# A change to a kernel

A Trainium2 kernel in raw Bass. Each change is traced through the code before it is run; then its result is given, and at the end why.

## The inputs

From the reference program:

~~~python
kernel_name = 'mk_pixart_resid_d1_seqx_r8_b65e8d'
~~~

The reference program's inputs, by name, type and shape:

~~~text
x: float32 [4, 512, 128]
ctx_1024: float32 [4, 77, 128]
condB_tau: float32 [4]
fside_BxS2_0: float32 [4, 77]
L0_xcond_Wq: float32 [128, 128]
L0_xcond_bq: float32 [128]
L0_xcond_Wk: float32 [128, 128]
L0_xcond_bk: float32 [128]
L0_xcond_Wv: float32 [128, 128]
L0_xcond_bv: float32 [128]
L0_xcond_Wo: float32 [128, 128]
L0_xcond_bo: float32 [128]
L0_ffn_expert_sel: float32 [64, 128]
L0_ffn_keys: float32 [64, 128, 128]
L0_ffn_values: float32 [64, 128, 128]
~~~

## The kernel

This version passes the check below. Parts that the changes do not touch are left out, as marked.

~~~python
from contextlib import ExitStack
import concourse.bass as bass
from concourse import mybir
F32 = mybir.dt.float32
BF16 = mybir.dt.bfloat16
F32R = mybir.dt.float32r
I32 = mybir.dt.int32
U32 = mybir.dt.uint32
ALU = mybir.AluOpType
ACT = mybir.ActivationFunctionType
AX = mybir.AxisListType
P = 128
B, L, D = 4, 512, 128
S = 77
H, E = 16, 8
HG = 4
NG = H // HG
R = HG * S
TR = R - 2 * P
RP = 2 * P + P // 2
NU = NG * 2 + NG // 2
HR = HG * E
T = L // P
NT = B * T
NE, TOPK = 64, 4
GROUPS = 2
BG = B // GROUPS
TG = T * BG
CAP = TG * TOPK + NE
CH = 4
NCH = GROUPS * CAP // CH
UN = 4
SCALE = 1.0 / float(E) ** 0.5
EPS = 1e-5
ZW = 4
def block_kernel(nc, x, ctx_in, tau, fside, Wq, bq, Wk, bk, Wv, bv, Wo, bo, esel, keys, values, out, xs, ys):
    xf = x.rearrange("b l d -> (b l) d")
    of = out.rearrange("b l d -> (b l) d")
    with ExitStack() as stack:
        def sb(name, shape, dt=F32):
            return stack.enter_context(nc.sbuf_tensor(name, shape, dt))
        def sem(name):
            return stack.enter_context(nc.semaphore(name))
        x_sb = sb("x_sb", [P, NT, D])
        x1_sb = x_sb
        xn2_sb = sb("xn2_sb", [P, NT, D])
# ... lines 47 to 56 left out
        vt = sb("vt", [P, B, 3, D])
        Vb = sb("Vb", [P, NU, 4, HR])
        ident = sb("ident", [P, P])
        identb = sb("identb", [P, P], BF16)
        onesf = sb("onesf", [P, P])
        onesb = sb("onesb", [P, P], BF16)
        tri = sb("tri", [P, P], BF16)
# ... lines 64 to 78 left out
        jcol = sb("jcol", [P, 1])
        gbase = sb("gbase", [P, 1])
# ... lines 81 to 88 left out
        xnT = sb("xnT", [P, L])
        qf = xnT
        qh = sb("qh", [P, L], F32R)
        ql = sb("ql", [P, L], F32R)
        qs = [sb(f"qs{k}", [P, NG, L], F32R) for k in range(BG)]
        Ks = [sb(f"Ks{k}", [P, NG, R], F32R) for k in range(BG)]
        KsT = [sb(f"KsT{k}", [P, NG, P], F32R) for k in range(BG)]
        mx = [sb(f"mx{k}", [P, T, H]) for k in range(BG)]
        negm = sb("negm", [P, T * NG, HR], BF16)
        PT = [sb(f"PT{k}", [P, NU, L]) for k in range(BG)]
        rden = sb("rden", [P, L])
        aT = sb("aT", [P, L])
        st2 = sb("st2", [P, T, 6])
# ... lines 102 to 109 left out
        tidf = sb("tidf", [P, T, 8])
        rgate = sb("rgate", [P, T, TOPK])
        gates = sb("gates", [P, NT * TOPK])
        OH = sb("OH", [P, TG, TOPK, NE])
        ctxT = OH[:].rearrange("p t k e -> p (t k e)")[:, 0:B * RP].rearrange("p (b r) -> p b r", b=B)
        mask = sb("mask", [P, TG, NE], BF16)
        cnt_i = sb("cnt_i", [P, NE], I32)
        cnt_t = sb("cnt_t", [P, NE], I32)
        ntile = sb("ntile", [P, NE])
        incl = sb("incl", [P, NE])
        excl = sb("excl", [P, NE])
        sbase = sb("sbase", [P, NE])
        pos = xnT[:].rearrange("p (t e) -> p t e", e=NE)
        slotf = sb("slotf", [P, TG * TOPK])
        slots = sb("slots", [P, NT * TOPK], I32)
        lecmp = sb("lecmp", [P, NE])
        ej = sb("ej", [P, 1])
        etab = sb("etab", [1, GROUPS * CAP], I32)
        pt0 = PT[0][:].rearrange("p v l -> p (v l)")
        pt1 = PT[1][:].rearrange("p v l -> p (v l)")
        o = 0
# ... lines 131 to 138 left out
        tau_rep, delta_bc, dl, d3 = [pt1[:, o + j * B * S:o + (j + 1) * B * S] for j in range(4)]
        wkS = pt1[:, o + 5 * B * S:o + 5 * B * S + NG * 3 * HR].rearrange("p (g r c) -> p g r c", g=NG, r=3)
        dh = pt1[:, o + 4 * B * S:o + 5 * B * S].bitcast(F32R)
        gb = pt0[:, 0:TG * TOPK * D].rearrange("p (j d) -> p j d", d=D)
        room = [pt1[:, j * CH * P:(j + 1) * CH * P] for j in range(NU)] + [pt0[:, j * CH * P:(j + 1) * CH * P] for j in range(NU - 2, NU)]
        xg = [room[k].rearrange("p (a d) -> p a d", a=CH) for k in range(UN)]
        xT, hr, hT, yb = room[4:6], room[6:8], room[8:10], room[10:12]
        ot = [xn1[:, k, :] for k in range(2)]
        psA = stack.enter_context(nc.psum_tensor("psA", [P, NG, 512], F32))
        psB = [stack.enter_context(nc.psum_tensor(f"psB{k}", [P, 512], F32)) for k in range(2)]
        psO = stack.enter_context(nc.psum_tensor("psO", [P, 512], F32))
        psM = stack.enter_context(nc.psum_tensor("psM", [P, 512], F32))
        mTp = psO[:, 0:256].bitcast(BF16)
        x0_in, x_in, w_in, k_in, v_in = sem("x0_in"), sem("x_in"), sem("w_in"), sem("k_in"), sem("v_in")
        zeroed = [sem(f"zeroed{g}") for g in range(GROUPS)]
        scattered = [sem(f"scattered{g}") for g in range(GROUPS)]
        ones_set = sem("ones_set")
        zero_set = sem("zero_set")
        ctxT_zeroed = sem("ctxT_zeroed")
        kb_zeroed = sem("kb_zeroed")
# ... lines 159 to 190 left out
        vb_set = sem("vb_set")
# ... lines 192 to 221 left out
        b_ps = sem("b_ps")
# ... lines 223 to 225 left out
        o_sb = sem("o_sb")
# ... lines 227 to 231 left out
        xn2_done = sem("xn2_done")
# ... lines 233 to 243 left out
        mask_done = sem("mask_done")
        route_ps = sem("route_ps")
        cnt_done = sem("cnt_done")
# ... lines 247 to 251 left out
        pos_done = sem("pos_done")
        prod_done = sem("prod_done")
        slotf_done = sem("slotf_done")
        slots_done = sem("slots_done")
        ej_done = sem("ej_done")
        ejT_ps = sem("ejT_ps")
        etab_done = sem("etab_done")
        step_done = sem("step_done")
# ... lines 260 to 267 left out
        acc_done = sem("acc_done")
        xg_in = [sem(f"xg_in{k}") for k in range(UN)]
        y_out = [sem(f"y_out{k}") for k in range(2)]
        gb_in = [sem(f"gb_in{k}") for k in range(TG)]
        o_out = [sem(f"o_out{k}") for k in range(2)]
        NSMALL = 14
        def at(m, d=0):
            return m[0] + (m[1] + d)
        block = stack.enter_context(nc.Block())
        def load_rows(sp, m, k):
            sp.dma_start(xg[k], xs[bass.ds(at(m) * (CH * P), CH * P), :].rearrange("(a p) d -> p a d", p=P)
                         ).then_inc(xg_in[k], 16)
        def store_rows(sp, m, k):
            sp.wait_ge(g_y_sb, at(m, 1))
            sp.dma_start(ys[bass.ds(at(m) * (CH * P), CH * P), :].rearrange("(a p) d -> p a d", p=P),
                         yb[k].rearrange("p (a d) -> p a d", a=CH)).then_inc(y_out[k], 16)
        @block.sync
        def _(sp):
            xv = xf.rearrange("(t p) d -> p t d", p=P)
            sp.dma_start(x_sb[:, 0:T], xv[:, 0:T]).then_inc(x0_in, 16)
            for j, w in enumerate((Wq, Wk, Wv, Wo)):
                sp.dma_start(w_nat[:, j], w).then_inc(w_in, 16)
            sp.dma_start(ctx_nat, ctx_in.rearrange("b s d -> s b d")).then_inc(w_in, 16)
            sp.dma_start(x_sb[:, T:NT], xv[:, T:NT]).then_inc(x_in, 16)
            sp.wait_ge(zero_set, 1)
            zr = P * ZW
            half = GROUPS * CAP * P // GROUPS // zr
            for j in range(half):
                sp.dma_start(xs[j * zr:(j + 1) * zr, :].rearrange("(p r) d -> p (r d)", p=P), zero[:]).then_inc(zeroed[0], 16)
            sp.dma_start(keys_sb[:], keys.rearrange("e d k -> d e k")).then_inc(k_in, 16)
            sp.dma_start(vals_sb[:], values.rearrange("e k v -> k e v")).then_inc(v_in, 16)
            for j in range(half, GROUPS * half):
                sp.dma_start(xs[j * zr:(j + 1) * zr, :].rearrange("(p r) d -> p (r d)", p=P), zero[:]).then_inc(zeroed[1], 16)
            per = NCH // GROUPS
            sp.wait_ge(o_ps, 2 * B)
            for g in range(GROUPS):
                sp.wait_ge(scattered[g], 16 * TG * TOPK)
                if g == 0:
                    for k in range(UN):
                        load_rows(sp, (0, k), k)
                    lo = 0
                else:
                    for k in range(UN):
                        m = g * per - UN + k
                        sp.wait_ge(g_xT_ps, m + 1)
                        load_rows(sp, (0, m + UN), k)
                        store_rows(sp, (0, m), k % 2)
                    lo = g * per
                hi = (g + 1) * per - UN
                with sp.Fori(lo // UN, hi // UN) as r:
                    for k in range(UN):
                        sp.wait_ge(g_xT_ps, r * UN + (k + 1))
                        load_rows(sp, (r * UN, k + UN), k)
                        store_rows(sp, (r * UN, k), k % 2)
            for k in range(UN):
                store_rows(sp, (0, NCH - UN + k), k % 2)
            with sp.Fori(0, NT // 2) as r:
                t0 = r * 2
                for k in range(2):
                    sp.wait_ge(acc_done, t0 * TOPK + (k + 1) * TOPK)
                    sp.dma_start(of[bass.ds((t0 + k) * P, P), :], ot[k]).then_inc(o_out[k], 16)
            for k in range(2):
                sp.wait_ge(o_out[k], 16 * NT // 2)
        @block.gpsimd
        def _(pool):
# ... lines 333 to 367 left out
            eye = ident[:].rearrange("p (g c) -> p g () c", g=NG)
            g.tensor_copy(selq[:, :, 0:2, :], eye.broadcast_to([P, NG, 2, HR])).then_inc(selq_set, 1)
            g.tensor_copy(selq[:, :, 4:5, :], eye).then_inc(selq_set, 1)
            for k in range(BG):
                g.memset(KsT[k][:].bitcast(F32), 0.0).then_inc(kb_zeroed, 1)
            g.memset(negm[:], 0.0).then_inc(negm_zeroed, 1)
            pool.wait_ge(negm_zeroed, 1)
# ... lines 375 to 390 left out
            def spread_keys(n, k):
                pool.wait_ge(k3_set, 1)
                pool.wait_ge(delta_set, 1)
                pool.wait_ge(hmask_set, 2)
                if n >= BG:
                    pool.wait_ge(b_ps, NU * (n - BG + 1))
                for gi in range(NG):
                    g.tensor_tensor(Ks[k][:, gi, 0:R].rearrange("p (h s) -> p h s", h=HG),
                                    K3[:, gi, n:n + 1, :].bitcast(F32).broadcast_to([P, HG, S]),
                                    hmask[:].rearrange("p h -> p h ()").broadcast_to([P, HG, S]), ALU.mult)
                for a in range(2):
                    ins = g.tensor_tensor(KsT[k][:].rearrange("p (b a) c -> p a b c", a=2)[:, a, :, 64 * a:64 * a + TR],
                                          K3[:].rearrange("p (b a) n s -> p a b n s", a=2)[:, a, :, n, S - TR:S].bitcast(F32),
                                          hmask[:, HG - 1:HG].rearrange("p h -> p h ()").broadcast_to([P, NG // 2, TR]),
                                          ALU.mult)
                ins.then_inc(kb_ready, 1)
            def rstd(n, ve, rs, eps, done):
                pool.wait_ge(eps, n + 1)
                g.tensor_tensor(rs[:], ve[:], mhalf[:], ALU.pow).then_inc(done, 1)
            def add_bo(n):
                pool.wait_ge(xn1_ready, n + 1)
                pool.wait_ge(w_in, 16 * NSMALL)
                g.tensor_tensor(x_sb[:, n * T:(n + 1) * T, :], x_sb[:, n * T:(n + 1) * T, :],
                                bo_bc[:].rearrange("p d -> p () d").broadcast_to([P, T, D]), ALU.add
                                ).then_inc(xb_ready, 1)
            scatters = []
            def scatter(count):
                for _ in range(min(count, len(scatters))):
                    j = scatters.pop(0)
                    g.indirect_dma_start(out=xs[:, :], out_offset=bass.IndirectOffsetOnAxis(ap=slots[:, j:j + 1], axis=0),
                                         in_=xn2_sb[:, j // TOPK, :], in_offset=None).then_inc(scattered[j // (TG * TOPK)], 16)
            def spread_values(b):
                pool.wait_ge(vt_sb, b + 1)
                if b:
                    pool.wait_ge(o_ps, 2 * b)
                for p in range(NG // 2):
                    for a in range(2):
                        cols = slice((2 * p + a) * HR, (2 * p + a + 1) * HR)
                        v0, tail = 5 * p + 2 * a, 5 * p + 4
                        g.tensor_tensor(Vb[:, v0:v0 + 2, a, :].rearrange("p c (h e) -> p c h e", h=HG),
                                        vt[:, b, 0:2, cols].rearrange("p c (h e) -> p c h e", h=HG),
                                        vmask[:, 0:2, :].rearrange("p c h -> p c h ()").broadcast_to([P, 2, HG, E]),
                                        ALU.mult)
                        ins = g.tensor_tensor(Vb[:, tail:tail + 1, a, :].rearrange("p c (h e) -> p c h e", h=HG),
                                              vt[:, b, 2:3, cols].rearrange("p c (h e) -> p c h e", h=HG),
                                              vmask[:, 2 + a:3 + a, :].rearrange("p c h -> p c h ()"
                                                                                 ).broadcast_to([P, 1, HG, E]), ALU.mult)
                ins.then_inc(vb_set, 1)
# ... lines 439 to 444 left out
            spread_keys(1, 1)
            add_bo(1)
            for n in range(B + 2):
                if BG <= n + 1 < B:
                    spread_keys(n + 1, (n + 1) % 2)
                if 2 <= n <= B:
                    spread_values(n - 1)
                if n >= 2:
                    rstd(n - 2, ve2, rs2, ve2_done, ln2_rstd)
                scatter(12 if n == B else len(scatters))
                if n + 2 < B:
                    rstd(n + 2, ve1, rs1, ve_done, ln1_rstd)
                if n + 2 < B:
                    add_bo(n + 2)
                if n >= BG + 1 and (n - 1) % BG == 0:
                    i = (n - 1) // BG - 1
                    pool.wait_ge(slots_done, i + 1)
                    pool.wait_ge(xn2_done, BG * (i + 1))
                    pool.wait_ge(zeroed[i], 16 * CAP // ZW)
                    scatters += [i * TG * TOPK + j for j in range(TG * TOPK)]
            scatter(len(scatters))
            for j in range(NT * TOPK):
                if j % (TG * TOPK) == 0:
                    grp = j // (TG * TOPK)
                    for k in range(2):
                        pool.wait_ge(y_out[k], 16 * NCH // 2 // GROUPS * (grp + 1))
                if j >= TG * TOPK:
                    pool.wait_ge(acc_done, j - TG * TOPK + 1)
                g.indirect_dma_start(out=gb[:, j % (TG * TOPK), :], out_offset=None, in_=ys[0:(grp + 1) * CAP * P, :],
                                     in_offset=bass.IndirectOffsetOnAxis(ap=slots[:, j:j + 1], axis=0)
                                     ).then_inc(gb_in[j // TOPK % TG], 16)
        @block.scalar
        def _(act):
            a = nc.scalar
# ... lines 479 to 508 left out
            def copy_shifts(n, k):
                act.wait_ge(mT_ps, n + 1)
                for gi in range(NG):
                    a.copy(qs[k][3 * HR:P, gi, :], mTp[gi * HR:(gi + 1) * HR, :]).then_inc(mT_sb, 1)
            def exps(n, k, v0, v1):
                for v in range(v0, v1):
                    act.wait_ge(b_ps, NU * n + v + 1)
                    a.activation(PT[k][:, v, :], psB[v % 2][:], ACT.Exp, scale=SCALE).then_inc(exp_done, 1)
# ... lines 517 to 523 left out
            def copy_xn2T(n, k):
                act.wait_ge(xn2T_ps, n + 1)
                a.copy(xn2T[:], psM[:]).then_inc(xn2T_sb, 1)
# ... lines 527 to 578 left out
            def copy_gxT(m, k):
                act.wait_ge(g_xT_ps, at(m, 1))
                a.copy(xT[k], psA[:, k, :]).then_inc(g_xT_sb, 1)
            def copy_ghT(m, k):
                act.wait_ge(g_hT_ps, at(m, 1))
                a.copy(hT[k], psB[k][:]).then_inc(g_hT_sb, 1)
# ... lines 585 to 593 left out
        def _(dve):
# ... lines 595 to 614 left out
            def ln_stats(n, src, st, stats):
                for t in range(T):
                    ins = v.bn_stats(st[:, t, :], src(n, t))
                ins.then_inc(stats, 1)
# ... lines 619 to 631 left out
            def x_tile(n, t):
                return x_sb[:, bass.ds(n * T + t, 1), :].rearrange("p a d -> p (a d)")
            def x1_tile(n, t):
                return x1_sb[:, bass.ds(n * T + t, 1), :].rearrange("p a d -> p (a d)")
            def norm1_stats(n):
                dve.wait_ge(x_in if n else x0_in, 16)
                ln_stats(n, x_tile, st1, ln1_stats)
                ln_aggr(n, st1, mv1, ve1, ln1_stats, ln1_aggr, ve_done)
            def norm1_apply(n):
                if n:
                    dve.wait_ge(xnT_ps, n)
                ln_apply(n, x_tile, xn1, mv1, rs1, ln1_aggr, ln1_rstd, xn1_ready)
# ... lines 644 to 665 left out
            def normalise(n):
                dve.wait_ge(o_sb, 4 * n + 4)
                v.reciprocal(rden[:], rden[:]).then_inc(rden_done, 1)
                dve.wait_ge(rden_done, n + 1)
                v.tensor_tensor(aT[:], aT[:], rden[:], ALU.mult).then_inc(att_done, 1)
# ... lines 671 to 680 left out
            def norm2_apply(n):
                ln_apply(n, x1_tile, xn2_sb[:, n * T:(n + 1) * T], mv2, rs2, ln2_aggr, ln2_rstd, xn2_done)
            def choose(n):
                dve.wait_ge(ex_done, n + 1)
                v.tensor_scalar(wv[:], ex[:], -1.0, -1.0, ALU.mult, ALU.add).then_inc(w_done, 1)
                dve.wait_ge(w_done, n + 1)
                for t in range(T):
                    ins = v.max(top[:, t, :], wv[:, t, :])
                ins.then_inc(top_done, 1)
                dve.wait_ge(top_done, n + 1)
                for t in range(T):
                    ins = v.max_index(tidx[:, t, :], top[:, t, :], wv[:, t, :])
                ins.then_inc(idx_done, 1)
                v.reciprocal(rgate[:], top[:, :, 0:TOPK]).then_inc(rgate_done, 1)
                dve.wait_ge(idx_done, n + 1)
                v.tensor_copy(tidf[:], tidx[:]).then_inc(tidf_done, 1)
                dve.wait_ge(tidf_done, n + 1)
                t0 = n % BG * T
                v.tensor_tensor(OH[:, t0:t0 + T], iota_e[:].rearrange("p e -> p () () e").broadcast_to([P, T, TOPK, NE]),
                                tidf[:, :, 0:TOPK].rearrange("p t k -> p t k ()").broadcast_to([P, T, TOPK, NE]),
                                ALU.is_equal).then_inc(oh_done, 1)
                dve.wait_ge(oh_done, n + 1)
                with nc.allow_low_precision(reason="sums of 0 and 1, at most 1: exact"):
                    v.tensor_reduce(mask[:, t0:t0 + T, :], OH[:, t0:t0 + T].rearrange("p t k e -> p t e k"), AX.X,
                                    ALU.add).then_inc(mask_done, 1)
                dve.wait_ge(rgate_done, n + 1)
                v.tensor_scalar(gates[:, bass.ds(n * (T * TOPK), T * TOPK)], rgate[:].rearrange("p t k -> p (t k)"),
                                -1.0, None, ALU.mult).then_inc(gates_done, 1)
            def route(i):
                dve.wait_ge(route_ps, i + 1)
                v.tensor_scalar(cnt_i[:], psA[:, 1, 0:NE], float(P - 1), None, ALU.add).then_inc(cnt_done, 1)
                dve.wait_ge(cnt_done, i + 1)
                v.tensor_scalar(cnt_t[:], cnt_i[:], 7, None, ALU.logical_shift_right).then_inc(shift_done, 1)
                dve.wait_ge(shift_done, i + 1)
                v.tensor_copy(ntile[:], cnt_t[:]).then_inc(ntile_done, 1)
                dve.wait_ge(ntile_done, i + 1)
                v.tensor_tensor_scan(incl[:], ntile[:], zeros64[:], gbase[:, 0:1], ALU.add, ALU.add).then_inc(incl_done, 1)
                dve.wait_ge(incl_done, i + 1)
                v.tensor_tensor(excl[:], incl[:], ntile[:], ALU.subtract).then_inc(excl_done, 1)
                dve.wait_ge(excl_done, i + 1)
                v.tensor_scalar(sbase[:], excl[:], float(P), None, ALU.mult).then_inc(base_done, 1)
                dve.wait_ge(base_done, i + 1)
                v.tensor_tensor(pos, psA[:, 0, :].rearrange("p (t e) -> p t e", t=TG),
                                sbase[:].rearrange("p e -> p () e").broadcast_to([P, TG, NE]), ALU.add
                                ).then_inc(pos_done, 1)
                dve.wait_ge(pos_done, i + 1)
                v.tensor_tensor(OH[:], OH[:], pos.rearrange("p t e -> p t () e").broadcast_to([P, TG, TOPK, NE]),
                                ALU.mult).then_inc(prod_done, 1)
                dve.wait_ge(prod_done, i + 1)
                v.tensor_reduce(slotf[:], OH[:].rearrange("p t k e -> p (t k) e"), AX.X, ALU.add).then_inc(slotf_done, 1)
                dve.wait_ge(slotf_done, i + 1)
                v.tensor_copy(slots[:, bass.ds(i * (TG * TOPK), TG * TOPK)], slotf[:]).then_inc(slots_done, 1)
                v.tensor_scalar(lecmp[0:CAP, :], incl[0:CAP, :], jcol[0:CAP, 0:1], 0.0, ALU.is_le, ALU.add,
                                accum_out=ej[0:CAP, :]).then_inc(ej_done, 1)
                dve.wait_ge(ej_done, i + 1)
                v.tensor_scalar(jcol[:], jcol[:], float(CAP), None, ALU.add).then_inc(step_done, 1)
                v.tensor_scalar(gbase[:], gbase[:], float(CAP), None, ALU.add).then_inc(step_done, 1)
            def tile_experts(i):
                dve.wait_ge(ejT_ps, i + 1)
                dve.wait_ge(step_done, 2 * i + 2)
                v.tensor_scalar(etab[0:1, bass.ds(i * CAP, CAP)], psA[0:1, 2, 0:CAP], float(NE - 1), None,
                                ALU.min).then_inc(etab_done, 1)
            norm1_stats(0)
            norm1_apply(0)
            dve.wait_ge(w_in, 16 * NSMALL)
# ... lines 746 to 786 left out
            for n in range(B + 2):
# ... lines 788 to 812 left out
                    choose(n - 2)
                if 1 <= n <= B:
                    normalise(n - 1)
                if n >= BG + 1 and (n - 1) % BG == 0:
                    route((n - 1) // BG - 1)
                    tile_experts((n - 1) // BG - 1)
            def relu_hidden(m, k):
                dve.wait_ge(g_h_ps, at(m, 1))
                v.tensor_scalar(hr[k], psA[:, 2 + k, :], 0.0, None, ALU.max).then_inc(g_h_sb, 1)
            def copy_out(m, k, stored):
                dve.wait_ge(g_y_ps, at(m, 1))
                if stored is not None:
                    dve.wait_ge(y_out[k], stored)
                v.tensor_copy(yb[k], (psO, psM)[k][:]).then_inc(g_y_sb, 1)
# ... lines 827 to 835 left out
            relu_hidden((0, NCH - 1), (NCH - 1) % 2)
            copy_out((0, NCH - 2), 0, (NCH - 2) * 8)
            copy_out((0, NCH - 1), 1, (NCH - 2) * 8)
            for i in range(GROUPS):
                for t in range(TG):
                    dve.wait_ge(gb_in[t], (i + 1) * (16 * TOPK))
                    if i or t >= 2:
                        dve.wait_ge(o_out[t % 2], i * (16 * TG // 2) + 16 * (t // 2))
                    for c in range(TOPK):
                        j = i * (TG * TOPK) + (t * TOPK + c)
                        if c:
                            dve.wait_ge(acc_done, j)
                        prev = ot[t % 2] if c else x1_sb[:, bass.ds(i * TG + t, 1), :].rearrange("p a d -> p (a d)")
                        v.scalar_tensor_tensor(out=ot[t % 2], in0=gb[:, t * TOPK + c, :], scalar=gates[:, bass.ds(j, 1)],
                                               in1=prev, op0=ALU.mult, op1=ALU.add).then_inc(acc_done, 1)
        @block.tensor
        def _(pe):
            t_ = nc.tensor
# ... lines 854 to 880 left out
            def turn_xn1(n):
                pe.wait_ge(xn1_ready, n + 1)
                if n:
                    pe.wait_ge(max_done, 2 * T * n)
                transposes(xn1, psA[:, NG - 1, :], xnT_ps)
            def project_q(n):
                pe.wait_ge(xnT_sb, n + 1)
                t_.matmul(psA[:, 2, :], wT[:, 0, :], xnT[:], start=True, stop=True).then_inc(q_ps, 1)
# ... lines 889 to 894 left out
            def scores_for_max(n, k, u):
                t, p = u // 2, u % 2
                if u == 0:
                    pe.wait_ge(kb_ready, n + 1)
                if u < 2:
                    pe.wait_ge(stack_sb, NG * n + 2 * p + 2)
                else:
                    pe.wait_ge(max_done, 2 * T * n + u - 1)
                for gi in range(2 * p, 2 * p + 2):
                    ins = t_.matmul(psA[:, gi, 0:R], qs[k][:, gi, t * P:(t + 1) * P], Ks[k][:, gi, 0:R],
                                    start=True, stop=True)
                ins.then_inc(a_ps, 1)
# ... lines 907 to 927 left out
            def attend(n, k, v):
                p, j = v // 5, v % 5
                if v == 0:
                    pe.wait_ge(exp_done, NU * (n + 1))
                    pe.wait_ge(vb_set, n + 1)
                if v == 5:
                    pe.wait_ge(o_sb, 4 * n + 2)
                ins = t_.matmul(psO[:], Vb[:, v].rearrange("p r c -> p (r c)"), PT[k][:, v, :],
                                start=(j == 0), stop=(j == 4))
                if j == 4:
                    ins.then_inc(o_ps, 1)
# ... lines 939 to 949 left out
            def logits(n):
                pe.wait_ge(xn2T_sb, n + 1)
                for t in range(T):
                    ins = t_.matmul(psM[:, t * NE:(t + 1) * NE], xn2T[:, t * P:(t + 1) * P], selT[:], start=True, stop=True)
                ins.then_inc(lg_ps, 1)
            def count(i):
                pe.wait_ge(mask_done, BG * (i + 1))
                po = psA[:, 0, :].rearrange("p (t e) -> p t e", e=NE)
                t_.matmul(po, tri[:], mask[:], start=True, stop=False)
                for t in range(TG - 1):
                    t_.matmul(po[:, t + 1:TG, :], onesb[:], mask[:, t:t + 1, :].broadcast_to([P, TG - 1 - t, NE]),
                              start=False, stop=(t == TG - 2))
                for t in range(TG):
                    ins = t_.matmul(psA[:, 1, 0:NE], onesb[:], mask[:, t, :], start=(t == 0), stop=(t == TG - 1))
                ins.then_inc(route_ps, 1)
            def turn_table(i):
                pe.wait_ge(ej_done, i + 1)
                t_.matmul(psA[0:1, 2, 0:CAP], ej[0:CAP, 0:1], ident[0:CAP, 0:CAP], start=True, stop=True
                          ).then_inc(ejT_ps, 1)
            pe.wait_ge(kTf_set, NG)
            turn_xn1(0)
            pe.wait_ge(wT_sb, 1)
# ... lines 972 to 981 left out
                scores_for_max(0, 0, u)
            pe.wait_ge(identb_set, 1)
            pe.wait_ge(vt_sb, B)
            pe.wait_ge(kb_zeroed, BG)
            pe.wait_ge(selT_sb, 1)
            pe.wait_ge(tri_set, 1)
            pe.wait_ge(den_set, 2 * NG)
            for n in range(B + 2):
# ... lines 990 to 1021 left out
                        logits(n - 2)
                    if 1 <= n <= B:
                        attend(n - 1, 1 - k, 2 + u)
                if n >= BG + 1 and (n - 1) % BG == 0:
                    count((n - 1) // BG - 1)
                    turn_table((n - 1) // BG - 1)
            def numbers(m, chunks):
                _, vals = nc.values_load_multi_w_load_instructions(
                    etab[0:1, bass.ds(at(m) * CH, chunks * CH)], engines=(mybir.EngineType.PE,), min_val=0, max_val=NE - 1,
                    skip_runtime_bounds_check_because="the table's values are capped where it is written")
                return [vals[c * CH:(c + 1) * CH] for c in range(chunks)]
            def turn_rows(m, k, arrived):
                pe.wait_ge(xg_in[k], arrived)
                if not isinstance(m[0], int) or m[1] >= 2:
                    pe.wait_ge(g_xT_sb, at(m, -1))
                for j in range(CH):
                    ins = t_.transpose(psA[:, k % 2, j * P:(j + 1) * P], xg[k][:, j, :], ident[:])
                ins.then_inc(g_xT_ps, 1)
# ... lines 1040 to 1059 left out
                    ins = t_.matmul((psO, psM)[k][:, j * D:(j + 1) * D], hT[k][:, j * P:(j + 1) * P],
                                    vals_sb[:, bass.ds(es[j], 1), :].rearrange("p a d -> p (a d)"), start=True, stop=True)
                ins.then_inc(g_y_ps, 1)
            pe.wait_ge(etab_done, GROUPS)
            pe.wait_ge(k_in, 16)
            pe.wait_ge(v_in, 16)
            turn_rows((0, 0), 0, 16)
# ... lines 1067 to 1090 left out
_INS = ["x", "ctx_1024", "condB_tau", "fside_BxS2_0", "L0_xcond_Wq", "L0_xcond_bq", "L0_xcond_Wk", "L0_xcond_bk",
        "L0_xcond_Wv", "L0_xcond_bv", "L0_xcond_Wo", "L0_xcond_bo", "L0_ffn_expert_sel", "L0_ffn_keys", "L0_ffn_values"]
def kernel(**inputs):
# ... lines 1094 to 1098 left out
    arrays, args = {}, []
    for name in _INS:
        a = _np.ascontiguousarray(inputs[name])
        arrays[f"in_{name}_dram"] = a
        args.append(nc.dram_tensor(f"in_{name}_dram", a.shape, _mybir.dt.from_np(a.dtype), kind="ExternalInput").ap())
    args.append(nc.dram_tensor("out_0_dram", (B, L, D), F32, kind="ExternalOutput").ap())
    for name in ("sorted_rows", "result_rows"):
        args.append(nc.dram_tensor(name, (GROUPS * CAP * P, D), F32, kind="Internal").ap())
    block_kernel(nc, *args)
    r = _run(nc, [arrays], core_ids=[0])
    return r.results[0]["out_0_dram"]
~~~

## The check

Each version is built for the chip and then run in the instruction-level simulator with its race detector on. The run must end, and the outputs must be finite and agree with the reference within bounds. A version can fail by a data race, a semaphore race, a deadlock, NaN or inf, wrong values, a read of memory that it has not written, or a refusal by the build. The simulator fills memory that was never written with NaN and refuses most reads of bytes that still belong to an earlier tile.

## Change 1, to the kernel above

~~~diff
--- before.py
+++ after.py
@@ -23,12 +23,13 @@
 T = L // P
 NT = B * T
 NE, TOPK = 64, 4
-GROUPS = 2
-BG = B // GROUPS
-TG = T * BG
-CAP = TG * TOPK + NE
+GROUP = (3, 1)
+FIRST = [sum(GROUP[:i]) for i in range(len(GROUP) + 1)]
+TG = [T * g for g in GROUP]
+CAP = [t * TOPK + NE for t in TG]
+TILE0 = [sum(CAP[:i]) for i in range(len(GROUP) + 1)]
 CH = 4
-NCH = GROUPS * CAP // CH
+NCH = TILE0[-1] // CH
 UN = 4
 SCALE = 1.0 / float(E) ** 0.5
 EPS = 1e-5
@@ -90,12 +91,12 @@
         qf = xnT
         qh = sb("qh", [P, L], F32R)
         ql = sb("ql", [P, L], F32R)
-        qs = [sb(f"qs{k}", [P, NG, L], F32R) for k in range(BG)]
-        Ks = [sb(f"Ks{k}", [P, NG, R], F32R) for k in range(BG)]
-        KsT = [sb(f"KsT{k}", [P, NG, P], F32R) for k in range(BG)]
-        mx = [sb(f"mx{k}", [P, T, H]) for k in range(BG)]
+        qs = [sb(f"qs{k}", [P, NG, L], F32R) for k in range(2)]
+        Ks = [sb(f"Ks{k}", [P, NG, R], F32R) for k in range(2)]
+        KsT = [sb(f"KsT{k}", [P, NG, P], F32R) for k in range(2)]
+        mx = [sb(f"mx{k}", [P, T, H]) for k in range(2)]
         negm = sb("negm", [P, T * NG, HR], BF16)
-        PT = [sb(f"PT{k}", [P, NU, L]) for k in range(BG)]
+        PT = [sb(f"PT{k}", [P, NU, L]) for k in range(2)]
         rden = sb("rden", [P, L])
         aT = sb("aT", [P, L])
         st2 = sb("st2", [P, T, 6])
@@ -110,21 +111,20 @@
         tidf = sb("tidf", [P, T, 8])
         rgate = sb("rgate", [P, T, TOPK])
         gates = sb("gates", [P, NT * TOPK])
-        OH = sb("OH", [P, TG, TOPK, NE])
-        ctxT = OH[:].rearrange("p t k e -> p (t k e)")[:, 0:B * RP].rearrange("p (b r) -> p b r", b=B)
-        mask = sb("mask", [P, TG, NE], BF16)
+        OH = sb("OH", [P, max(TG), TOPK, NE], BF16)
+        ctxT = OH[:].rearrange("p t k e -> p (t k e)")[:, 0:2 * B * RP].bitcast(F32).rearrange("p (b r) -> p b r", b=B)
+        mask = sb("mask", [P, max(TG), NE], BF16)
         cnt_i = sb("cnt_i", [P, NE], I32)
         cnt_t = sb("cnt_t", [P, NE], I32)
         ntile = sb("ntile", [P, NE])
         incl = sb("incl", [P, NE])
         excl = sb("excl", [P, NE])
         sbase = sb("sbase", [P, NE])
-        pos = xnT[:].rearrange("p (t e) -> p t e", e=NE)
-        slotf = sb("slotf", [P, TG * TOPK])
+        slotf = sb("slotf", [P, max(TG) * TOPK])
         slots = sb("slots", [P, NT * TOPK], I32)
         lecmp = sb("lecmp", [P, NE])
-        ej = sb("ej", [P, 1])
-        etab = sb("etab", [1, GROUPS * CAP], I32)
+        ej = sb("ej", [P, len(GROUP)])
+        etab = sb("etab", [1, TILE0[-1]], I32)
         pt0 = PT[0][:].rearrange("p v l -> p (v l)")
         pt1 = PT[1][:].rearrange("p v l -> p (v l)")
         o = 0
@@ -139,7 +139,13 @@
         tau_rep, delta_bc, dl, d3 = [pt1[:, o + j * B * S:o + (j + 1) * B * S] for j in range(4)]
         wkS = pt1[:, o + 5 * B * S:o + 5 * B * S + NG * 3 * HR].rearrange("p (g r c) -> p g r c", g=NG, r=3)
         dh = pt1[:, o + 4 * B * S:o + 5 * B * S].bitcast(F32R)
-        gb = pt0[:, 0:TG * TOPK * D].rearrange("p (j d) -> p j d", d=D)
+        pos = pt0[:, 0:max(TG) * NE].rearrange("p (t e) -> p t e", e=NE)
+        prod = pt0[:, 1024:2048].rearrange("p (t k e) -> p t k e", k=TOPK, e=NE)
+        free = [pt0[:, t * TOPK * D:(t + 1) * TOPK * D] for t in range(8)]
+        for used in (vt[:].rearrange("p b c d -> p (b c d)"), OH[:].rearrange("p t k e -> p (t k e)").bitcast(F32),
+                     Vb[:].rearrange("p v r c -> p (v r c)")):
+            free += [used[:, t * TOPK * D:(t + 1) * TOPK * D] for t in range(used.shape[1] // (TOPK * D))]
+        gb = [place.rearrange("p (j d) -> p j d", d=D) for place in free[0:NT]]
         room = [pt1[:, j * CH * P:(j + 1) * CH * P] for j in range(NU)] + [pt0[:, j * CH * P:(j + 1) * CH * P] for j in range(NU - 2, NU)]
         xg = [room[k].rearrange("p (a d) -> p a d", a=CH) for k in range(UN)]
         xT, hr, hT, yb = room[4:6], room[6:8], room[8:10], room[10:12]
@@ -150,8 +156,8 @@
         psM = stack.enter_context(nc.psum_tensor("psM", [P, 512], F32))
         mTp = psO[:, 0:256].bitcast(BF16)
         x0_in, x_in, w_in, k_in, v_in = sem("x0_in"), sem("x_in"), sem("w_in"), sem("k_in"), sem("v_in")
-        zeroed = [sem(f"zeroed{g}") for g in range(GROUPS)]
-        scattered = [sem(f"scattered{g}") for g in range(GROUPS)]
+        zeroed = [sem(f"zeroed{g}") for g in range(len(GROUP))]
+        scattered = [sem(f"scattered{g}") for g in range(len(GROUP))]
         ones_set = sem("ones_set")
         zero_set = sem("zero_set")
         ctxT_zeroed = sem("ctxT_zeroed")
@@ -268,7 +274,7 @@
         acc_done = sem("acc_done")
         xg_in = [sem(f"xg_in{k}") for k in range(UN)]
         y_out = [sem(f"y_out{k}") for k in range(2)]
-        gb_in = [sem(f"gb_in{k}") for k in range(TG)]
+        gb_in = [sem(f"gb_in{k}") for k in range(NT)]
         o_out = [sem(f"o_out{k}") for k in range(2)]
         NSMALL = 14
         def at(m, d=0):
@@ -291,29 +297,28 @@
             sp.dma_start(x_sb[:, T:NT], xv[:, T:NT]).then_inc(x_in, 16)
             sp.wait_ge(zero_set, 1)
             zr = P * ZW
-            half = GROUPS * CAP * P // GROUPS // zr
+            half = CAP[0] * P // zr
             for j in range(half):
                 sp.dma_start(xs[j * zr:(j + 1) * zr, :].rearrange("(p r) d -> p (r d)", p=P), zero[:]).then_inc(zeroed[0], 16)
             sp.dma_start(keys_sb[:], keys.rearrange("e d k -> d e k")).then_inc(k_in, 16)
             sp.dma_start(vals_sb[:], values.rearrange("e k v -> k e v")).then_inc(v_in, 16)
-            for j in range(half, GROUPS * half):
+            for j in range(half, TILE0[-1] * P // zr):
                 sp.dma_start(xs[j * zr:(j + 1) * zr, :].rearrange("(p r) d -> p (r d)", p=P), zero[:]).then_inc(zeroed[1], 16)
-            per = NCH // GROUPS
             sp.wait_ge(o_ps, 2 * B)
-            for g in range(GROUPS):
-                sp.wait_ge(scattered[g], 16 * TG * TOPK)
+            for g in range(len(GROUP)):
+                sp.wait_ge(scattered[g], 16 * TG[g] * TOPK)
                 if g == 0:
                     for k in range(UN):
                         load_rows(sp, (0, k), k)
                     lo = 0
                 else:
                     for k in range(UN):
-                        m = g * per - UN + k
+                        m = TILE0[g] // CH - UN + k
                         sp.wait_ge(g_xT_ps, m + 1)
                         load_rows(sp, (0, m + UN), k)
                         store_rows(sp, (0, m), k % 2)
-                    lo = g * per
-                hi = (g + 1) * per - UN
+                    lo = TILE0[g] // CH
+                hi = TILE0[g + 1] // CH - UN
                 with sp.Fori(lo // UN, hi // UN) as r:
                     for k in range(UN):
                         sp.wait_ge(g_xT_ps, r * UN + (k + 1))
@@ -368,7 +373,7 @@
             eye = ident[:].rearrange("p (g c) -> p g () c", g=NG)
             g.tensor_copy(selq[:, :, 0:2, :], eye.broadcast_to([P, NG, 2, HR])).then_inc(selq_set, 1)
             g.tensor_copy(selq[:, :, 4:5, :], eye).then_inc(selq_set, 1)
-            for k in range(BG):
+            for k in range(2):
                 g.memset(KsT[k][:].bitcast(F32), 0.0).then_inc(kb_zeroed, 1)
             g.memset(negm[:], 0.0).then_inc(negm_zeroed, 1)
             pool.wait_ge(negm_zeroed, 1)
@@ -392,8 +397,8 @@
                 pool.wait_ge(k3_set, 1)
                 pool.wait_ge(delta_set, 1)
                 pool.wait_ge(hmask_set, 2)
-                if n >= BG:
-                    pool.wait_ge(b_ps, NU * (n - BG + 1))
+                if n >= 2:
+                    pool.wait_ge(b_ps, NU * (n - 1))
                 for gi in range(NG):
                     g.tensor_tensor(Ks[k][:, gi, 0:R].rearrange("p (h s) -> p h s", h=HG),
                                     K3[:, gi, n:n + 1, :].bitcast(F32).broadcast_to([P, HG, S]),
@@ -418,7 +423,7 @@
                 for _ in range(min(count, len(scatters))):
                     j = scatters.pop(0)
                     g.indirect_dma_start(out=xs[:, :], out_offset=bass.IndirectOffsetOnAxis(ap=slots[:, j:j + 1], axis=0),
-                                         in_=xn2_sb[:, j // TOPK, :], in_offset=None).then_inc(scattered[j // (TG * TOPK)], 16)
+                                         in_=xn2_sb[:, j // TOPK, :], in_offset=None).then_inc(scattered[j // (TG[0] * TOPK)], 16)
             def spread_values(b):
                 pool.wait_ge(vt_sb, b + 1)
                 if b:
@@ -445,34 +450,34 @@
             spread_keys(1, 1)
             add_bo(1)
             for n in range(B + 2):
-                if BG <= n + 1 < B:
+                if 2 <= n + 1 < B:
                     spread_keys(n + 1, (n + 1) % 2)
                 if 2 <= n <= B:
                     spread_values(n - 1)
+                if n > B:
+                    scatter(8)
                 if n >= 2:
                     rstd(n - 2, ve2, rs2, ve2_done, ln2_rstd)
-                scatter(12 if n == B else len(scatters))
+                scatter(len(scatters))
                 if n + 2 < B:
                     rstd(n + 2, ve1, rs1, ve_done, ln1_rstd)
                 if n + 2 < B:
                     add_bo(n + 2)
-                if n >= BG + 1 and (n - 1) % BG == 0:
-                    i = (n - 1) // BG - 1
+                if n - 1 in FIRST[1:]:
+                    i = FIRST.index(n - 1) - 1
                     pool.wait_ge(slots_done, i + 1)
-                    pool.wait_ge(xn2_done, BG * (i + 1))
-                    pool.wait_ge(zeroed[i], 16 * CAP // ZW)
-                    scatters += [i * TG * TOPK + j for j in range(TG * TOPK)]
+                    pool.wait_ge(xn2_done, n - 1)
+                    pool.wait_ge(zeroed[i], 16 * CAP[i] // ZW)
+                    scatters += [FIRST[i] * T * TOPK + j for j in range(TG[i] * TOPK)]
             scatter(len(scatters))
             for j in range(NT * TOPK):
-                if j % (TG * TOPK) == 0:
-                    grp = j // (TG * TOPK)
+                grp = 0 if j < TG[0] * TOPK else 1
+                if j in (0, TG[0] * TOPK):
                     for k in range(2):
-                        pool.wait_ge(y_out[k], 16 * NCH // 2 // GROUPS * (grp + 1))
-                if j >= TG * TOPK:
-                    pool.wait_ge(acc_done, j - TG * TOPK + 1)
-                g.indirect_dma_start(out=gb[:, j % (TG * TOPK), :], out_offset=None, in_=ys[0:(grp + 1) * CAP * P, :],
+                        pool.wait_ge(y_out[k], 16 * TILE0[grp + 1] // CH // 2)
+                g.indirect_dma_start(out=gb[j // TOPK][:, j % TOPK, :], out_offset=None, in_=ys[0:TILE0[grp + 1] * P, :],
                                      in_offset=bass.IndirectOffsetOnAxis(ap=slots[:, j:j + 1], axis=0)
-                                     ).then_inc(gb_in[j // TOPK % TG], 16)
+                                     ).then_inc(gb_in[j // TOPK], 16)
         @block.scalar
         def _(act):
             a = nc.scalar
@@ -695,7 +700,11 @@
                 dve.wait_ge(idx_done, n + 1)
                 v.tensor_copy(tidf[:], tidx[:]).then_inc(tidf_done, 1)
                 dve.wait_ge(tidf_done, n + 1)
-                t0 = n % BG * T
+                i = 0 if n < FIRST[1] else 1
+                t0 = (n - FIRST[i]) * T
+                if i:
+                    dve.wait_ge(prod_done, FIRST[i])
+                    dve.wait_ge(route_ps, i)
                 v.tensor_tensor(OH[:, t0:t0 + T], iota_e[:].rearrange("p e -> p () () e").broadcast_to([P, T, TOPK, NE]),
                                 tidf[:, :, 0:TOPK].rearrange("p t k -> p t k ()").broadcast_to([P, T, TOPK, NE]),
                                 ALU.is_equal).then_inc(oh_done, 1)
@@ -708,38 +717,44 @@
                                 -1.0, None, ALU.mult).then_inc(gates_done, 1)
             def route(i):
                 dve.wait_ge(route_ps, i + 1)
-                v.tensor_scalar(cnt_i[:], psA[:, 1, 0:NE], float(P - 1), None, ALU.add).then_inc(cnt_done, 1)
+                v.tensor_scalar(cnt_i[:], psA[:, 3, 0:NE], float(P - 1), None, ALU.add).then_inc(cnt_done, 1)
                 dve.wait_ge(cnt_done, i + 1)
                 v.tensor_scalar(cnt_t[:], cnt_i[:], 7, None, ALU.logical_shift_right).then_inc(shift_done, 1)
                 dve.wait_ge(shift_done, i + 1)
                 v.tensor_copy(ntile[:], cnt_t[:]).then_inc(ntile_done, 1)
                 dve.wait_ge(ntile_done, i + 1)
+                if i:
+                    dve.wait_ge(step_done, 2 * i)
                 v.tensor_tensor_scan(incl[:], ntile[:], zeros64[:], gbase[:, 0:1], ALU.add, ALU.add).then_inc(incl_done, 1)
                 dve.wait_ge(incl_done, i + 1)
                 v.tensor_tensor(excl[:], incl[:], ntile[:], ALU.subtract).then_inc(excl_done, 1)
                 dve.wait_ge(excl_done, i + 1)
                 v.tensor_scalar(sbase[:], excl[:], float(P), None, ALU.mult).then_inc(base_done, 1)
                 dve.wait_ge(base_done, i + 1)
-                v.tensor_tensor(pos, psA[:, 0, :].rearrange("p (t e) -> p t e", t=TG),
-                                sbase[:].rearrange("p e -> p () e").broadcast_to([P, TG, NE]), ALU.add
+                v.tensor_tensor(pos[:, 0:TG[i], :],
+                                psA[:, 0:2, :].rearrange("p a c -> p (a c)")[:, 0:TG[i] * NE].rearrange("p (t e) -> p t e", e=NE),
+                                sbase[:].rearrange("p e -> p () e").broadcast_to([P, TG[i], NE]), ALU.add
                                 ).then_inc(pos_done, 1)
                 dve.wait_ge(pos_done, i + 1)
-                v.tensor_tensor(OH[:], OH[:], pos.rearrange("p t e -> p t () e").broadcast_to([P, TG, TOPK, NE]),
-                                ALU.mult).then_inc(prod_done, 1)
-                dve.wait_ge(prod_done, i + 1)
-                v.tensor_reduce(slotf[:], OH[:].rearrange("p t k e -> p (t k) e"), AX.X, ALU.add).then_inc(slotf_done, 1)
-                dve.wait_ge(slotf_done, i + 1)
-                v.tensor_copy(slots[:, bass.ds(i * (TG * TOPK), TG * TOPK)], slotf[:]).then_inc(slots_done, 1)
-                v.tensor_scalar(lecmp[0:CAP, :], incl[0:CAP, :], jcol[0:CAP, 0:1], 0.0, ALU.is_le, ALU.add,
-                                accum_out=ej[0:CAP, :]).then_inc(ej_done, 1)
+                for b in range(GROUP[i]):
+                    done = FIRST[i] + b
+                    if done:
+                        dve.wait_ge(slotf_done, done)
+                    v.tensor_tensor(prod, OH[:, b * T:(b + 1) * T],
+                                    pos[:, b * T:(b + 1) * T].rearrange("p t e -> p t () e").broadcast_to([P, T, TOPK, NE]),
+                                    ALU.mult).then_inc(prod_done, 1)
+                    dve.wait_ge(prod_done, done + 1)
+                    v.tensor_reduce(slotf[:, b * T * TOPK:(b + 1) * T * TOPK], prod.rearrange("p t k e -> p (t k) e"),
+                                    AX.X, ALU.add).then_inc(slotf_done, 1)
+                dve.wait_ge(slotf_done, FIRST[i + 1])
+                j0, nj = FIRST[i] * T * TOPK, TG[i] * TOPK
+                v.tensor_copy(slots[:, j0:j0 + nj], slotf[:, 0:nj]).then_inc(slots_done, 1)
+                c = CAP[i]
+                v.tensor_scalar(lecmp[0:c, :], incl[0:c, :], jcol[0:c, 0:1], 0.0, ALU.is_le, ALU.add,
+                                accum_out=ej[0:c, i:i + 1]).then_inc(ej_done, 1)
                 dve.wait_ge(ej_done, i + 1)
-                v.tensor_scalar(jcol[:], jcol[:], float(CAP), None, ALU.add).then_inc(step_done, 1)
-                v.tensor_scalar(gbase[:], gbase[:], float(CAP), None, ALU.add).then_inc(step_done, 1)
-            def tile_experts(i):
-                dve.wait_ge(ejT_ps, i + 1)
-                dve.wait_ge(step_done, 2 * i + 2)
-                v.tensor_scalar(etab[0:1, bass.ds(i * CAP, CAP)], psA[0:1, 2, 0:CAP], float(NE - 1), None,
-                                ALU.min).then_inc(etab_done, 1)
+                v.tensor_scalar(jcol[:], jcol[:], float(c), None, ALU.add).then_inc(step_done, 1)
+                v.tensor_scalar(gbase[:], gbase[:], float(c), None, ALU.add).then_inc(step_done, 1)
             norm1_stats(0)
             norm1_apply(0)
             dve.wait_ge(w_in, 16 * NSMALL)
@@ -813,9 +828,10 @@
                     choose(n - 2)
                 if 1 <= n <= B:
                     normalise(n - 1)
-                if n >= BG + 1 and (n - 1) % BG == 0:
-                    route((n - 1) // BG - 1)
-                    tile_experts((n - 1) // BG - 1)
+                if n - 1 in FIRST[1:]:
+                    route(FIRST.index(n - 1) - 1)
+            dve.wait_ge(ejT_ps, len(GROUP))
+            v.tensor_scalar(etab[:], psA[0:1, 2, 0:TILE0[-1]], float(NE - 1), None, ALU.min).then_inc(etab_done, 1)
             def relu_hidden(m, k):
                 dve.wait_ge(g_h_ps, at(m, 1))
                 v.tensor_scalar(hr[k], psA[:, 2 + k, :], 0.0, None, ALU.max).then_inc(g_h_sb, 1)
@@ -836,18 +852,17 @@
             relu_hidden((0, NCH - 1), (NCH - 1) % 2)
             copy_out((0, NCH - 2), 0, (NCH - 2) * 8)
             copy_out((0, NCH - 1), 1, (NCH - 2) * 8)
-            for i in range(GROUPS):
-                for t in range(TG):
-                    dve.wait_ge(gb_in[t], (i + 1) * (16 * TOPK))
-                    if i or t >= 2:
-                        dve.wait_ge(o_out[t % 2], i * (16 * TG // 2) + 16 * (t // 2))
-                    for c in range(TOPK):
-                        j = i * (TG * TOPK) + (t * TOPK + c)
-                        if c:
-                            dve.wait_ge(acc_done, j)
-                        prev = ot[t % 2] if c else x1_sb[:, bass.ds(i * TG + t, 1), :].rearrange("p a d -> p (a d)")
-                        v.scalar_tensor_tensor(out=ot[t % 2], in0=gb[:, t * TOPK + c, :], scalar=gates[:, bass.ds(j, 1)],
-                                               in1=prev, op0=ALU.mult, op1=ALU.add).then_inc(acc_done, 1)
+            for t in range(NT):
+                dve.wait_ge(gb_in[t], 16 * TOPK)
+                if t >= 2:
+                    dve.wait_ge(o_out[t % 2], 16 * (t // 2))
+                for c in range(TOPK):
+                    j = t * TOPK + c
+                    if c:
+                        dve.wait_ge(acc_done, j)
+                    prev = ot[t % 2] if c else x1_sb[:, t, :]
+                    v.scalar_tensor_tensor(out=ot[t % 2], in0=gb[t][:, c, :], scalar=gates[:, j:j + 1],
+                                           in1=prev, op0=ALU.mult, op1=ALU.add).then_inc(acc_done, 1)
         @block.tensor
         def _(pe):
             t_ = nc.tensor
@@ -953,19 +968,22 @@
                     ins = t_.matmul(psM[:, t * NE:(t + 1) * NE], xn2T[:, t * P:(t + 1) * P], selT[:], start=True, stop=True)
                 ins.then_inc(lg_ps, 1)
             def count(i):
-                pe.wait_ge(mask_done, BG * (i + 1))
-                po = psA[:, 0, :].rearrange("p (t e) -> p t e", e=NE)
-                t_.matmul(po, tri[:], mask[:], start=True, stop=False)
-                for t in range(TG - 1):
-                    t_.matmul(po[:, t + 1:TG, :], onesb[:], mask[:, t:t + 1, :].broadcast_to([P, TG - 1 - t, NE]),
-                              start=False, stop=(t == TG - 2))
-                for t in range(TG):
-                    ins = t_.matmul(psA[:, 1, 0:NE], onesb[:], mask[:, t, :], start=(t == 0), stop=(t == TG - 1))
+                pe.wait_ge(mask_done, FIRST[i + 1])
+                for bank in range((TG[i] + 7) // 8):
+                    t0, t1 = 8 * bank, min(8 * bank + 8, TG[i])
+                    po = psA[:, bank, 0:(t1 - t0) * NE].rearrange("p (t e) -> p t e", e=NE)
+                    t_.matmul(po, tri[:], mask[:, t0:t1], start=True, stop=False)
+                    for t in range(t1 - 1):
+                        t2 = max(t + 1, t0)
+                        t_.matmul(po[:, t2 - t0:t1 - t0, :], onesb[:], mask[:, t:t + 1, :].broadcast_to([P, t1 - t2, NE]),
+                                  start=False, stop=(t == t1 - 2))
+                for t in range(TG[i]):
+                    ins = t_.matmul(psA[:, 3, 0:NE], onesb[:], mask[:, t, :], start=(t == 0), stop=(t == TG[i] - 1))
                 ins.then_inc(route_ps, 1)
             def turn_table(i):
                 pe.wait_ge(ej_done, i + 1)
-                t_.matmul(psA[0:1, 2, 0:CAP], ej[0:CAP, 0:1], ident[0:CAP, 0:CAP], start=True, stop=True
-                          ).then_inc(ejT_ps, 1)
+                t_.matmul(psA[0:1, 2, TILE0[i]:TILE0[i + 1]], ej[0:CAP[i], i:i + 1], ident[0:CAP[i], 0:CAP[i]],
+                          start=True, stop=True).then_inc(ejT_ps, 1)
             pe.wait_ge(kTf_set, NG)
             turn_xn1(0)
             pe.wait_ge(wT_sb, 1)
@@ -982,7 +1000,7 @@
                 scores_for_max(0, 0, u)
             pe.wait_ge(identb_set, 1)
             pe.wait_ge(vt_sb, B)
-            pe.wait_ge(kb_zeroed, BG)
+            pe.wait_ge(kb_zeroed, 2)
             pe.wait_ge(selT_sb, 1)
             pe.wait_ge(tri_set, 1)
             pe.wait_ge(den_set, 2 * NG)
@@ -1022,9 +1040,13 @@
                         logits(n - 2)
                     if 1 <= n <= B:
                         attend(n - 1, 1 - k, 2 + u)
-                if n >= BG + 1 and (n - 1) % BG == 0:
-                    count((n - 1) // BG - 1)
-                    turn_table((n - 1) // BG - 1)
+                if n - 1 in FIRST[1:]:
+                    i = FIRST.index(n - 1) - 1
+                    if i:
+                        pe.wait_ge(pos_done, i)
+                    count(i)
+            for i in range(len(GROUP)):
+                turn_table(i)
             def numbers(m, chunks):
                 _, vals = nc.values_load_multi_w_load_instructions(
                     etab[0:1, bass.ds(at(m) * CH, chunks * CH)], engines=(mybir.EngineType.PE,), min_val=0, max_val=NE - 1,
@@ -1060,7 +1082,7 @@
                     ins = t_.matmul((psO, psM)[k][:, j * D:(j + 1) * D], hT[k][:, j * P:(j + 1) * P],
                                     vals_sb[:, bass.ds(es[j], 1), :].rearrange("p a d -> p (a d)"), start=True, stop=True)
                 ins.then_inc(g_y_ps, 1)
-            pe.wait_ge(etab_done, GROUPS)
+            pe.wait_ge(etab_done, 1)
             pe.wait_ge(k_in, 16)
             pe.wait_ge(v_in, 16)
             turn_rows((0, 0), 0, 16)
@@ -1103,7 +1125,7 @@
         args.append(nc.dram_tensor(f"in_{name}_dram", a.shape, _mybir.dt.from_np(a.dtype), kind="ExternalInput").ap())
     args.append(nc.dram_tensor("out_0_dram", (B, L, D), F32, kind="ExternalOutput").ap())
     for name in ("sorted_rows", "result_rows"):
-        args.append(nc.dram_tensor(name, (GROUPS * CAP * P, D), F32, kind="Internal").ap())
+        args.append(nc.dram_tensor(name, (TILE0[-1] * P, D), F32, kind="Internal").ap())
     block_kernel(nc, *args)
     r = _run(nc, [arrays], core_ids=[0])
     return r.results[0]["out_0_dram"]
~~~

### Trace

1. Hunks in order:
   - Constants: GROUP=(3,1), FIRST=[0,3,4], TG=[12,4], CAP=[112,80], TILE0=[0,112,192], NCH=192/4=48.
   - `qs`, `Ks`, `KsT`, `mx`, `PT` take a literal 2.
   - `OH` becomes BF16 with 12 tiles. `ctxT` is a bitcast of it. `mask`, `slotf`, `ej` are resized.
   - `pos` and `prod` move into pt0. `gb` becomes 16 places over pt0, `vt`, `OH`, `Vb`.
   - Semaphore lists: `zeroed`, `scattered`, and `gb_in` with 16 entries.
   - SP zeroing, load and store bounds.
   - Pool: `spread_keys` wait, scatter schedule, gathers.
   - DVE: `choose`, `route`, a single `etab` write, final accumulation.
   - PE: `count` over banks 0, 1, 3, and `turn_table` after the loop in bank 2.
   - DRAM sizes.

2. SP numbers. zr=512, half=112*128/512=28, total 24576/512=48. `zeroed[0]` reaches 448, and Pool waits 16*112//4=448. `zeroed[1]` gets 20 DMAs, 320, and Pool waits 320. For g=0, hi=28-4=24, so Fori(0,6) loads chunks to 27 and stores 0..23. For g=1 the peel has m=24..27, loads 28..31 and stores 24..27. Then Fori(7,11) loads to 47 and stores 28..43, and the tail stores 44..47. All 48 are covered once.

3. Could SP hang at `scattered[1]`? It needs 16*16=256, with j=48..63 giving j//48=1. `scattered[0]` needs 768 from 48 scatters. Pool issues every scatter before it waits on `y_out`, so no scatter depends on a store. No cycle there.

4. Pool order. Group points are n=4 and n=5. At n=4 Pool runs spread_values(3) and rstd(2), then waits slots_done 1, xn2_done 3 and zeroed. DVE's choose(2), normalise(3) and route(0) at n=4 need only things Pool issued earlier. At n=5, scatter(8) precedes rstd(3) and the rest follow it. The wait is then slots_done 2 and xn2_done 4, and the last 16 scatters come after the loop. The `b_ps` wait NU*(n-1) equals the old NU*(n-BG+1) with BG=2.

5. `OH` as BF16: 12*4*64=3072 elements, 6144 bytes against 8192 before. `ctxT` needs 2*4*320=2560 elements, which fits. Values are 0 and 1, exact. `mask` keeps its low-precision scope. `mask` grows 512 bytes, `slotf` 64 and `ej` 4, so SBUF shrinks overall. choose(0) still first overwrites at n=3, and with fewer bytes.

6. Is `OH` or `mask` overwritten too early by batch 3? choose(3) has t0=0 and waits prod_done 3 and route_ps 1. route(0) increments `prod_done` three times, and count(0) increments `route_ps` after its last mask read. Both were issued at n=4 and choose(3) is at n=5, so the waits are meetable and cover the reads.

7. `count(0)`. Bank 0: tri on mask[0:8], N=512, then t=0..6 with stop at 6. Bank 1: tri on mask[8:12], N=256. For t=0..7, t2=8 covers all four tiles; t=8,9,10 start at 9,10,11, and stop falls on t=10=t1-2. Bank 3 sums 12 tiles. Each bank has one open group, and its first matmul clears only that bank's bits. For group 1, bank 0 takes tiles 0..3 with t=0..2. Prefix counts are right.

8. `route`. DVE reads psA banks 0..1 flattened, 768 columns, into pos[0:768]. Prod is pt0[1024:2048], 4*4*64=1024 floats, disjoint from pos. For b=0,1,2 the waits are slotf_done b and prod_done b+1; for group 1, slotf_done 3 and prod_done 4. `slots` gets [0:48] and then [48:64]. Does the scan see the stepped `gbase`? `step_done` 2 is awaited, and `jcol` is covered by the same count. Rows 0:112 and 0:80 with jcol=p and p+112 give the two table parts, since the steps add 112 after group 0. Tile bounds hold: 48+64=112 and 16+64=80.

9. Is pt0 free at n=4? PT[0] holds batch 2, read by attend(2) at n=3. DVE's normalise(2) waited o_sb 12, which follows both o_ps increments of batch 2. attend(3) reads PT[1]. Pos and prod are written after those reads. `pos` no longer touches `xnT`, which removes a hazard rather than adding one.

10. PSUM reuse between groups. PE waits pos_done 1 before count(1). DVE passed cnt_done before pos, so banks 0, 1 and 3 have been read. Banks 0, 1, 3 at count(0): mask_done 3 comes from DVE after its earlier maxima work. Bank 3 is the novelty. Could another PE write reach it between count(0) and the `cnt_i` read? The printed bank 3 writers are `turn_xn1` and scores, whose batches ended. project_out(3) may be issued at n=5 after normalise(3), which precedes route(0); its bank is in left-out lines and is not guessed. Printed lines show no conflict.

11. `turn_table`. It follows all loop work and waits ej_done 1, then 2. It writes psA[0:1,2,0:112] and [112:192]. The second start=True clears bits for the bank but not data, as the Trainium skill's PSUM page states, so the first part survives. `ej` has a column each, so the late first read is safe. DVE waits ejT_ps 2, writes all 192 entries and increments `etab_done` once; PE waits for 1. The removed step_done 4 wait guarded no later reader printed.

12. `gb` places. pt0[0:4096] gives 8, `vt` 1536/512=3, `OH` as F32 1536/512=3, `Vb` 10*4*32=1280 gives 2: sixteen. yb is room[10:12]=pt0[4096:5120], disjoint. When does the first gather write? After y_out 16*112//4//2=224 on both k, which is 14 stores each. Those stores descend from etab_done, hence from route(1), the last OH, pos and prod reads. `o_ps` 8, awaited by SP, covers Vb and PT reads; `vb_set`, awaited by attend(3), covers Pool's vt reads. Second wait 384=24 stores each.

13. Removing the gather's acc_done wait: every tile has its own place and own `gb_in`, 64 for four gathers, so nothing is reused and the full count is awaited. DVE's o_out wait 16*(t//2) matches the stores for t=2..15. ys rows for group 0 end at 14336, and later stores write above that. Eight more semaphores appear; the total cannot be formed here.

14. Weighing: no fault follows from the printed lines. The riskiest access is gather data landing in `OH`, `vt`, `Vb` and pt0, closed by the `y_out` wait behind `etab_done` and `o_ps`. The remaining doubt is bank 3 against unseen project_out. The forecast is that it passes.

Verdict before the run: it passes the check (chance of passing: 80 in 100).

### Result

The version failed with a data race.

~~~text
PsumBankConflict: PSUM bank conflict (core 0): PE WRITE(psO) and the earlier Activation READ(psO) both use PSUM bank 6, partitions 0-31, and nothing orders them: the earlier instruction is Activation instruction #112 and engine PE is only synchronized with Activation instructions through #110.
Prior Instruction I-1102 : ACT TensorCopy out=[dt.float32@aT_set+32768:[[512, 64], [1, 512]]] in=[dt.float32@psO_set:[[512, 64], [1, 512]]]  update:S[o_sb]++1
Current Instruction I-2230 :  PE Matmult wait:S[vb_set]>=4 out=[dt.float32@psO_set:[[512, 128], [1, 512]]] in=[dt.float32@PT1_set:[[5120, 128], [1, 512]], dt.float32@Vb_set:[[1280, 128], [1, 128]]] start_tensor_calc=True stop_tensor_calc=False tile_size=(128, 128) tile_position=(0, 0) 
~~~

## Trying a fix

PE's write, I-2230, waits for `vb_set` 4 and has start set, so it is attend(3) at v=0. The earlier read, I-1102, is Activation instruction #112: it copies psO[0:64] to aT[64:128] and increments `o_sb`, likely batch 2's last copy. PE knows Activation only through #110. The waits at v=0 are `exp_done` 40 and `vb_set` 4; Pool raises the latter after `o_ps` 6, which shows matmuls done, not psO copied out. Before the change, `turn_table(0)` at n=3 waited for `ej_done` 1, which DVE raises after `normalise(2)` has waited for `o_sb` 12. Moving `turn_table` behind the loop, and group 0 to n=4, removed that order. A repair can give v=0 the wait for the previous batch's copies, `o_sb` 4n, beside v=5's 4n+2.

~~~diff
--- before.py
+++ after.py
@@ -946,4 +946,6 @@
                     pe.wait_ge(exp_done, NU * (n + 1))
                     pe.wait_ge(vb_set, n + 1)
+                    if n:
+                        pe.wait_ge(o_sb, 4 * n)
                 if v == 5:
                     pe.wait_ge(o_sb, 4 * n + 2)
~~~

The wait for `o_sb` 12 puts both copies of batch 2's second half before attend(3) writes psO. It should not deadlock: the old PE already waited for `ej_done` 1, and so for `o_sb` 12, at the end of n=3. Batches 1 and 2 need the same order, which left-out waits likely gave. The remaining risk is a second order lost with that synchronization, above all a left-out projection into a psA bank that route(0) still reads. Chance of passing: 77 in 100.

The patched version passed the check.

The run confirms the missing order into `psO`: with the wait at v=0 the check passes, though the patched version was not run on a chip. It is a cure and gives up only the overlap that was the fault. The first kernel passed without the wait, and there `attend(1)` and `attend(2)` come before `turn_table(0)`, so left-out lines must already order batches 1 and 2 and the wait is redundant there. The run also shows no conflict from the feared projection bank. The printed lines show no other place to mend.

## Why change 1 failed

The deciding rule is the check's: two engines' accesses to one PSUM bank and the same partitions must be ordered. The Trainium skill's PSUM page says that the hardware neither arbitrates nor stalls them, and `start=True` overwrites the data. A chip is exposed to a collision or lost sums; how often was not run.

The trace in hindsight. Step 11 went wrong. It judged the move of `turn_table` only by `ej` and bank 2: "It follows all loop work and waits ej_done 1, then 2." It never asked what the old `ej_done` wait at n=3 had also ordered. No step visited `psO`.

The printed code pointed to the gap, though left-out lines could have held another wait. The `v == 0` branch of `attend` has no `o_sb` wait, and `v == 5` waits for only `4 * n + 2` of its own batch. On DVE, `normalise(n)` waits for all `4 * n + 4`, and `route` follows it.

Step 9 even named `normalise(2)` and `o_sb` 12, but used them for PT[0] and not for PE. Step 10 limited PSUM reuse to banks 0, 1 and 3, and its doubt about bank 3 was not what the message reported. Step 14 then left bank 3 as the only doubt, and its forecast of a pass was wrong.

To carry over. When a change delays or moves a block that waits on another engine, trace each moved wait back through that engine's earlier waits, and check every buffer, in PSUM or SBUF, that the waiting engine reads or writes between the wait's old place and its new one. A semaphore that proves the matmuls finished does not prove their result was copied out.
